# Batching the operand sums of the seven-product block multiply on the vector engine

A Trainium2 kernel in raw Bass, reviewed for correctness before it was run.

## The reference

~~~python
import numpy as np
import jax
import jax.numpy as jnp
def _softmax(x, axis=-1):
    return jax.nn.softmax(x, axis=axis)
def _gelu(x):
    return jax.nn.gelu(x, approximate=True)
def _silu(x):
    return jax.nn.silu(x)
def _sigmoid(x):
    return jax.nn.sigmoid(x)
def _layernorm(x, axis=-1, eps=1e-05):
    m = jnp.mean(x, axis=axis, keepdims=True)
    v = jnp.var(x, axis=axis, keepdims=True)
    return (x - m) / jnp.sqrt(v + eps)
def _scatter_add(tgt, idx, src, axis=0):
    return tgt.at[idx].add(src)
def _segment_sum(src, seg, n):
    return jax.ops.segment_sum(src, seg, n)
kernel_name = 'mk_adaln_ffn_d1_seqx_r4_418668'
def setup_inputs(seed: int=0):
    np.random.seed(seed)
    _w = jnp.asarray
    def _rec_inputs():
        import jax
        import jax.numpy as jnp
        _rk = jax.random.key(seed)
        x = -0.000125 + 0.9999 * jax.random.normal(jax.random.fold_in(_rk, 1), (32, 64, 1024), jnp.float32)
        _lenS = 64 - jax.random.randint(jax.random.fold_in(_rk, 7), (32,), 0, max(1, 64 // 4) + 1, jnp.int32)
        _lenS2 = 64 - jax.random.randint(jax.random.fold_in(_rk, 8), (32,), 0, max(1, 64 // 4) + 1, jnp.int32)
        itok_B_0_7 = jax.random.randint(jax.random.fold_in(_rk, 11), (32,), 0, 8, jnp.int32)
        return (x, itok_B_0_7)
    x, itok_B_0_7 = _rec_inputs()
    def _L0_cond_setup():
        import jax, jax.numpy as jnp
        import numpy as np
        TOP_K = 2
        LANG_BIAS = 5.0
        SCALING = 32.0 / 16.0
        LANGUAGE_PAD_ID = -1
        key = jax.random.key(seed)
        ks = jax.random.split(key, 6)
        B, T, D, O, E, R = (4, 512, 1024, 1024, 8, 16)
        x = jax.random.normal(ks[0], (B, T, D), dtype=jnp.float32)
        language_ids = jax.random.randint(ks[1], (B,), 0, E).astype(jnp.int64)
        W = jax.random.normal(ks[2], (O, D), dtype=jnp.float32) * (1.0 / np.sqrt(D))
        Wr = jax.random.normal(ks[3], (E, D), dtype=jnp.float32) * (1.0 / np.sqrt(D))
        A = jax.random.normal(ks[4], (E, R, D), dtype=jnp.float32) * (1.0 / np.sqrt(D))
        Bm = jax.random.normal(ks[5], (O, R), dtype=jnp.float32) * 0.0
        Bm = jnp.broadcast_to(Bm, (E, O, R)) + jax.random.normal(ks[5], (E, O, R), dtype=jnp.float32) * 0.02
        return {'x': x, 'language_ids': language_ids, 'W': W, 'Wr': Wr, 'A': A, 'B': Bm}
    _L0_cond_all = _L0_cond_setup()
    _L0_cond_in = {k: v for k, v in _L0_cond_all.items() if k in ('W', 'Wr', 'A', 'B')}
    del _L0_cond_all
    def _L0_ffn_setup():
        import jax, jax.numpy as jnp
        import numpy as np
        SCALE = 16.0 / 8.0
        key = jax.random.key(seed)
        ks = jax.random.split(key, 6)
        B, S, IN, OUT, E, R = (4, 512, 1024, 1024, 4, 8)
        x = jax.random.normal(ks[0], (B, S, IN), dtype=jnp.float32)
        W = jax.random.normal(ks[1], (OUT, IN), dtype=jnp.float32) * 0.02
        b = jax.random.normal(ks[2], (OUT,), dtype=jnp.float32) * 0.02
        A = jax.random.normal(ks[3], (E, R, IN), dtype=jnp.float32) * 0.02
        Bm = jax.random.normal(ks[4], (E, OUT, R), dtype=jnp.float32) * 0.02
        Wr = jax.random.normal(ks[5], (E, IN), dtype=jnp.float32) * 0.02
        return {'x': x, 'W': W, 'b': b, 'A': A, 'Bm': Bm, 'Wr': Wr}
    _L0_ffn_all = _L0_ffn_setup()
    _L0_ffn_in = {k: v for k, v in _L0_ffn_all.items() if k in ('W', 'b', 'A', 'Bm', 'Wr')}
    del _L0_ffn_all
    return {'x': x, 'itok_B_0_7': itok_B_0_7, 'L0_cond_W': _L0_cond_in['W'], 'L0_cond_Wr': _L0_cond_in['Wr'], 'L0_cond_A': _L0_cond_in['A'], 'L0_cond_B': _L0_cond_in['B'], 'L0_ffn_W': _L0_ffn_in['W'], 'L0_ffn_b': _L0_ffn_in['b'], 'L0_ffn_A': _L0_ffn_in['A'], 'L0_ffn_Bm': _L0_ffn_in['Bm'], 'L0_ffn_Wr': _L0_ffn_in['Wr']}
def reference(x, itok_B_0_7, L0_cond_W, L0_cond_Wr, L0_cond_A, L0_cond_B, L0_ffn_W, L0_ffn_b, L0_ffn_A, L0_ffn_Bm, L0_ffn_Wr):
    import jax
    import jax.numpy as jnp
    def _L0_cond_ref(x, language_ids, W, Wr, A, B):
        import jax, jax.numpy as jnp
        import numpy as np
        TOP_K = 2
        LANG_BIAS = 5.0
        SCALING = 32.0 / 16.0
        LANGUAGE_PAD_ID = -1
        base = jnp.einsum('btd,od->bto', x, W)
        E = Wr.shape[0]
        logits = jnp.einsum('btd,ed->bte', x.astype(jnp.float32), Wr.astype(jnp.float32))
        expert_targets = language_ids
        valid = expert_targets >= 0
        tgt = jnp.where(valid, expert_targets, 0)
        bias = jax.nn.one_hot(tgt, E, dtype=logits.dtype) * LANG_BIAS
        bias = jnp.where(valid[:, None], bias, 0.0)
        logits = logits + bias[:, None, :]
        topw, topi = jax.lax.top_k(logits, TOP_K)
        weights = jax.nn.softmax(topw, axis=-1)
        gates = jnp.sum(jax.nn.one_hot(topi, E, dtype=weights.dtype) * weights[..., None], axis=-2)
        gates = gates.astype(x.dtype)
        h = jnp.einsum('btd,erd->bter', x, A)
        lora_out = jnp.einsum('bter,bte,eor->bto', h, gates, B)
        return base + SCALING * lora_out
    def _L0_ffn_ref(x, W, b, A, Bm, Wr):
        import jax, jax.numpy as jnp
        import numpy as np
        SCALE = 16.0 / 8.0
        base_out = jnp.einsum('bsi,oi->bso', x, W) + b
        gates = jax.nn.softmax(jnp.einsum('bsi,ei->bse', x, Wr), axis=-1)
        proj_r = jnp.einsum('bsi,eri->bser', x, A)
        lora_out = jnp.einsum('bser,eor->bseo', proj_r, Bm)
        lora_mix = jnp.einsum('bse,bseo->bso', gates * SCALE, lora_out)
        return base_out + lora_mix
    x = x + _L0_ffn_ref(_L0_cond_ref(x, itok_B_0_7, L0_cond_W, L0_cond_Wr, L0_cond_A, L0_cond_B), L0_ffn_W, L0_ffn_b, L0_ffn_A, L0_ffn_Bm, L0_ffn_Wr)
    return x
_drawn_inputs = setup_inputs
def setup_inputs(seed=0):
    import zlib
    import numpy as np
    out = dict(_drawn_inputs(seed))
    spreads = {}
    factors = {'L0_cond_Wr': 6.978, 'L0_ffn_b': 3.315, 'L0_ffn_Wr': 3.433}
    for name, (base, spread) in spreads.items():
        noise = np.random.default_rng([zlib.crc32(name.encode()), seed]).standard_normal(out[name].shape)
        drawn = base * np.exp(spread * noise) if base else spread * noise
        out[name] = jnp.asarray(drawn.astype(out[name].dtype))
    for name, factor in factors.items():
        out[name] = (out[name] * factor).astype(out[name].dtype)
    return out
~~~

## The kernel before

This version passed the check below.

Parts that the change does not touch are left out, as marked.

~~~python
import concourse.bass as bass
from concourse import mybir
from contextlib import ExitStack
def adaln_ffn_kernel(nc, part_2, part_1, part_3, part_4, tokens, gate_proj, mix_rows, language, out):
    F32 = mybir.dt.float32
    F32R = mybir.dt.float32r
    I32 = mybir.dt.int32
    U32 = mybir.dt.uint32
    ALU = mybir.AluOpType
    ACT = mybir.ActivationFunctionType
    AX = mybir.AxisListType
    P = 128
    BANK = 512
    D = out.shape[1]
    KC = D // P
    HALF = KC // 2
    TILES = out.shape[0] // P
    PAIRS = TILES // 2
    E1 = 8
    ER1 = gate_proj.shape[2] - E1
    R1 = ER1 // E1
    E2 = 4
    MIX = mix_rows.shape[0]
# ... lines 24 to 26 left out
    LANG_BIAS = 5.0
    HB = part_4.shape[2]
    HZ = D // 2
    HSEC = HB - HZ
    ROWS_A = HALF * P
    MCOLS = 2 * HB
    WIDE = 354
    HTAIL = HB - WIDE
    ZT = HZ - WIDE
    GH = (ER1 + E1) // 2
    NARROW = GH + HTAIL
    GATE_AT = WIDE - GH
    SEC_AT = GH + ZT
    STORED = 3 * P
    CUT = (0, 2 * P, HB)
    WARM_UP = 7
    STEPS_F = 7 * HALF
    RING = 6
# ... lines 45 to 49 left out
    S_MADE = {S2: 2, S1: 2, S3: 3, S4: 4}
    S_NO_FIRST = {S2: 1, S1: 2, S3: 3, S4: 4}
    S_NO = {S2: 1, S3: 2, S1: 3, S4: 4}
    BANK_A, BANK_B, BANK_C, BANK_D, BANK_T, BANK_U, BANK_WARM = 3, 0, 1, 2, 4, 7, 7
    BANK_NA, BANK_NB, BANK_NC = 6, 7, 4
    FIRST_BANK = (0, 0, 1, 1)
    SECOND_BANK = (2, 3, 6, 7)
    RT_BANK = 4
    ctx = ExitStack()
    with ctx:
        def sb(name, shape, dt=F32):
            return ctx.enter_context(nc.sbuf_tensor(name, shape, dt))
        def sem(name):
            return ctx.enter_context(nc.semaphore(name))
# ... lines 64 to 68 left out
        with nc.sbuf_tensor("c_plain", [P, 4, HALF, HB], F32) as c_plain:
# ... lines 70 to 95 left out
        with nc.sbuf_tensor("bt_high", [P, KC, P], F32R) as bt_high, \
                nc.sbuf_tensor("bt_low", [P, KC, P], F32R) as bt_low:
            pass
        stage = sb("stage", [P, 2, D])
        IN_W = ROWS_A + P + HB
        with nc.sbuf_tensor("in_1", [P, HALF, IN_W], F32) as in_1, \
                nc.sbuf_tensor("in_2", [P, HALF, IN_W], F32) as in_2, \
                nc.sbuf_tensor("in_3", [P, HALF, 2 * ROWS_A + HB], F32) as in_3, \
                nc.sbuf_tensor("in_4", [P, HALF, HB], F32) as in_4, \
                nc.sbuf_tensor("a_sum", [P, HALF, ROWS_A], F32) as a_sum, \
                nc.sbuf_tensor("a_high", [P, RING, ROWS_A], F32R) as a_high, \
                nc.sbuf_tensor("a_low", [P, RING, ROWS_A], F32R) as a_low, \
                nc.sbuf_tensor("b_high", [P, RING, HB], F32R) as b_high, \
                nc.sbuf_tensor("b_low", [P, RING, HB], F32R) as b_low:
# ... lines 110 to 117 left out
        block_pair(B22, "c22", cw_high, cw_low)
        block_pair(T2, "t2", t_high, t_low)
        s_plain = sb("s_plain", [P, 4, HALF, P])
        block_pair(T1, "t1", t_high, t_low)
# ... lines 122 to 128 left out
        block_pair(B11, "c11", cw_high, cw_low)
        block_pair(T3, "t3", t_high, t_low)
        s_low = sb("s_low", [P, 4, HALF, P], F32R)
        s_high = sb("s_high", [P, 4, HALF, P], F32R)
        block_pair(B21, "c21", cw_high, cw_low)
        block_pair(T4, "t4", t_high, t_low)
        narrow = sb("narrow", [P, 2, 2, NARROW])
        sums = ctx.enter_context(nc.psum_tensor("sums", [P, 8, BANK], F32))
        ut_psum = sums[:, BANK_U, 0:2 * P].rearrange("p (t c) -> p t c", t=2)
        a11 = in_1[:, :, 0:ROWS_A]
        a12 = in_2[:, :, 0:ROWS_A]
        a21 = in_3[:, :, 0:ROWS_A]
        a22 = in_3[:, :, ROWS_A:2 * ROWS_A]
        b11 = in_1[:, :, ROWS_A:ROWS_A + HB]
        b21 = in_2[:, :, ROWS_A:ROWS_A + HB]
        b12 = in_3[:, :, 2 * ROWS_A:2 * ROWS_A + HB]
        b22 = in_4[:, :, :]
        s1 = s2 = a_sum[:, :, :]
        s4, s3 = a12, a21
        t1 = t2 = b11
        t3, t4 = b12, b21
        A_OF = {Q_P2: a12, Q_P1: a11, Q_P5: s1, Q_P3: s4, Q_P6: s2, Q_P7: s3, Q_P4: a22}
        B_OF = {Q_P2: b21, Q_P1: b11, Q_P5: t1, Q_P3: b22, Q_P6: t2, Q_P7: t3, Q_P4: t4}
        LOW_RANK = {Q_P2: HALF, Q_P1: 0, Q_P5: 0, Q_P3: HALF}
# ... lines 153 to 162 left out
        TN_ORDER = (T1, T3, T2, T4)
        here_1 = [sem(f"here_1_{k}") for k in range(HALF)]
        here_2 = [sem(f"here_2_{k}") for k in range(HALF)]
        here_3 = [sem(f"here_3_{k}") for k in range(HALF)]
        here_4 = [sem(f"here_4_{k}") for k in range(HALF)]
        here_2_first = [sem(f"here_2_first_{i}") for i in range(3)]
        gate_here = sem("gate_here")
# ... lines 170 to 182 left out
        op_split = sem("op_split")
        f_s1 = sem("f_s1")
        f_s2 = sem("f_s2")
        f_s3 = sem("f_s3")
        f_s4 = sem("f_s4")
        f_t1 = sem("f_t1")
        f_t2 = sem("f_t2")
        f_t3 = sem("f_t3")
        f_t4 = sem("f_t4")
        stepped = sem("stepped")
        upper_done = sem("upper_done")
# ... lines 194 to 342 left out
        def sync_program(sp):
# ... lines 344 to 351 left out
            for k in range(HALF):
                sp.dma_start(in_4[:, k, :], part_4[k]).then_inc(here_4[k], 16)
            sp.dma_start(gate_in, gate_proj.rearrange("p k c -> p (k c)")).then_inc(gate_here, 16)
            sp.dma_start(mix_in, mix_rows).then_inc(mix_here, 16)
# ... lines 356 to 417 left out
        def scalar_program(act):
# ... lines 419 to 424 left out
            act.wait_ge(here_2_first[0], 16)
            copy(a_high[:, 0, 2 * P:ROWS_A], a12[:, 0, 2 * P:ROWS_A]).then_inc(first_high, 1)
            act.wait_ge(here_2[0], 16)
            copy(a_high[:, 0, 0:2 * P], a12[:, 0, 0:2 * P]).then_inc(first_high, 1)
            act.wait_ge(here_2_first[2], 16)
            copy(b_high[:, 0, CUT[1]:HB], b21[:, 0, CUT[1]:HB]).then_inc(first_high, 1)
            copy(bt_high[:, HALF, :], low_rank_in[Q_P2][:, 0, :]).then_inc(first_high, 1)
            def round_step(n):
# ... lines 433 to 439 left out
                elif q == Q_P5:
                    act.wait_ge(f_s1, k + 1)
                    act.wait_ge(f_t1, k + 1)
                elif q == Q_P3:
                    act.wait_ge(f_s4, k + 1)
                    act.wait_ge(here_4[k], 16)
                elif q == Q_P6:
                    act.wait_ge(f_s2, k + 1)
                    act.wait_ge(f_t2, k + 1)
                elif q == Q_P7:
                    act.wait_ge(f_s3, k + 1)
                    act.wait_ge(f_t3, k + 1)
                else:
                    act.wait_ge(f_t4, k + 1)
                ins = copy(a_high[:, n % RING, :], A_OF[q][:, k, :])
                if n == 1:
# ... lines 456 to 520 left out
            act.wait_ge(added_out, 4)
            round_tail(C12)
            round_step(26)
            round_step(27)
            act.wait_ge(added_out, 8)
            round_tail(C22)
            act.wait_ge(op_split, STEPS_F)
            act.wait_ge(t1_made, 1)
            round_t(T1, C11)
            round_block(B22, C22)
            act.wait_ge(t2_made, 1)
            round_t(T2, C11)
            act.wait_ge(stepped, STEPS_F)
            round_s(0, S2, s_first)
            round_s(0, S1, s_first)
            act.wait_ge(added_out, 12)
            round_tail(C21)
            round_s(0, S3, s_first)
            round_s(0, S4, s_first)
            act.wait_ge(t3_made, 1)
            round_t(T3, C12)
            round_block(B21, C21)
            def round_tn(n, made):
                act.wait_ge(made, 1)
                copy(tn_high[n], narrow_of(C12 if n == T3 else C11)).then_inc(tn_rounded, 1)
            def round_next(j, n, done):
                act.wait_ge(done, j)
                round_s(j, n)
            def pair(j, first=False, second=False, last=False):
                steady = not first and not second
                if not first:
                    round_next(j, S4, p3_done)
                if second:
                    round_tn(T1, t1n_made)
                    round_tn(T3, t3n_made)
                    act.wait_ge(narrow_ready, 2)
                    round_tn(T2, t2n_made)
                if steady:
                    act.wait_ge(tails_out, j)
                    act.wait_ge(p1n_done, j - 1)
                    copy(narrow[:, 1, 0, :], narrow_bank(BANK_NA)).then_inc(r1n_read, 1)
                    act.wait_ge(p2n_done, j - 1)
                    copy(narrow[:, 0, 0, :], narrow_bank(BANK_NA)).then_inc(n11_out, 1)
                act.wait_ge(top_ready, j + 1)
                for t in range(2):
                    ins = nc.scalar.activation(pair_exp[:, t:t + 1], top[:, t, 0:1], ACT.Exp, bias=top[:, t, 1:2],
                                               scale=-1.0)
                ins.then_inc(pair_exp_ready, 1)
                if not first:
                    act.wait_ge(stored[1], 16 * j)
                act.wait_ge(p1_done, j + 1)
                copy(rows[:, 1, wide_at(0)], bank(BANK_A)).then_inc(r1_read, 1)
                if first:
                    act.wait_ge(t4_made, 1)
                    round_t(T4, C11)
                if steady and not last:
                    round_next(j + 1, S2, p6_done)
                if steady and not last:
                    act.wait_ge(p2_done, j + 1)
                    round_x(j + 1, 0)
                if steady and not last:
                    act.wait_ge(u_half_turned, j - 1)
                    copy(half_of(ut_high, 0), ut_plain_half(0)).then_inc(ut_half_high, 1)
                act.wait_ge(u_turned, j + 1)
                if steady and not last:
                    copy(half_of(ut_high, 1), ut_plain_half(1)).then_inc(ut_high_ready, 1)
                else:
                    copy(ut_high[:, :, :], ut_psum).then_inc(ut_high_ready, 1)
                if second:
                    round_tn(T4, t4n_made)
                    round_next(j + 1, S2, p6_done)
                act.wait_ge(neg_max_ready, j + 1)
                for t in range(2):
                    ins = nc.scalar.activation(y_exp[:, t, :], sec[:, t, 0:E2], ACT.Exp,
                                               bias=neg_max[:, t:t + 1], accum_out=y_sum[:, t:t + 1])
                ins.then_inc(y_exp_ready, 1)
                if not steady:
                    act.wait_ge(p2_done, j + 1)
                    round_x(j + 1, 0)
                act.wait_ge(v_turned, j + 1)
                copy(vt[2 * ER2:3 * ER2, :, :], vt_plain[0:ER2, :, :])
                copy(vt[0:ER2, :, :], vt_plain[0:ER2, :, :]).then_inc(v_rounded, 1)
                if not first and not last:
                    round_next(j + 1, S3, p7_done)
                if not steady:
                    if not first:
                        act.wait_ge(stored[0], 16 * j)
                    act.wait_ge(tails_done, j + 1)
                    copy(rows_tail, tails(GH, SEC_AT)).then_inc(tails_copied, 1)
                if not last:
                    act.wait_ge(p4_done, j + 1)
                    round_x(j + 1, 1)
                if not first:
                    act.wait_ge(stored[0], 16 * j)
                act.wait_ge(a_done, j + 1)
                copy(rows[:, 0, wide_at(0)], bank(BANK_A)).then_inc(a_out, 1)
                if first:
                    round_next(j + 1, S2, p6_done)
                    round_next(j + 1, S3, p7_done)
                if not last:
                    round_next(j + 1, S1, p5_done)
            pair(0, first=True)
            pair(1, second=True)
            with act.Fori(2, PAIRS - 1) as j:
                pair(j)
            pair(PAIRS - 1, last=True)
            act.wait_ge(a_out, PAIRS)
            act.wait_ge(tails_out, PAIRS)
            act.dma_start(out[(TILES - 2) * P:(TILES - 1) * P, stored_at(0)], rows[:, 0, stored_at(0)])\
                .then_inc(stored_a, 16)
        def vector_program(dve):
            dve.wait_ge(ident_made, 2)
            nc.vector.tensor_scalar(vt[3 * ER2:MIX, :, :], ident[3 * ER2:MIX, :].unsqueeze(1).to_broadcast([2, 2, P]),
                                    0.0, 1.0, ALU.mult, ALU.add).then_inc(ones_made, 1)
            def low_part(dst, src, high):
                return nc.vector.tensor_tensor(dst, src, as_f32(high), ALU.subtract)
            def minus(dst, a, b):
                return nc.vector.tensor_tensor(dst, a, b, ALU.subtract)
            dve.wait_ge(here_2_first[1], 16)
            nc.vector.tensor_copy(b_high[:, 0, 0:CUT[1]], b21[:, 0, 0:CUT[1]]).then_inc(first_b_high, 1)
            dve.wait_ge(first_high, 1)
            low_part(a_low[:, 0, 2 * P:ROWS_A], a12[:, 0, 2 * P:ROWS_A], a_high[:, 0, 2 * P:ROWS_A])\
                .then_inc(first_low, 1)
            dve.wait_ge(first_b_high, 1)
            low_part(b_low[:, 0, 0:CUT[1]], b21[:, 0, 0:CUT[1]], b_high[:, 0, 0:CUT[1]]).then_inc(first_low, 1)
            dve.wait_ge(first_high, 2)
            low_part(a_low[:, 0, 0:2 * P], a12[:, 0, 0:2 * P], a_high[:, 0, 0:2 * P]).then_inc(first_low, 1)
            dve.wait_ge(first_high, 3)
            low_part(b_low[:, 0, CUT[1]:HB], b21[:, 0, CUT[1]:HB], b_high[:, 0, CUT[1]:HB]).then_inc(first_low, 1)
            dve.wait_ge(first_high, 4)
            low_part(bt_low[:, HALF, :], low_rank_in[Q_P2][:, 0, :], bt_high[:, HALF, :]).then_inc(op_split, 1)
            def split_step(n):
                q, k = of_step(n)
                dve.wait_ge(op_a_high, n)
                low_part(a_low[:, n % RING, :], A_OF[q][:, k, :], a_high[:, n % RING, :])
                if q in (Q_P2, Q_P1):
                    c = LOW_RANK[q] + k
                    low_part(bt_low[:, c, :], low_rank_in[q][:, k, :], bt_high[:, c, :])
                dve.wait_ge(op_b_high, n - 1)
                low_part(b_low[:, n % RING, :], B_OF[q][:, k, :], b_high[:, n % RING, :]).then_inc(op_split, 1)
            def add_identity(c):
                diagonal = c_plain[:, c, :, :].rearrange("p k c -> p (k c)")
                first = diagonal[:, 0:(HALF - 1) * (HB + P)].rearrange("p (k c) -> p k c", c=HB + P)[:, :, 0:P]
                last = diagonal[:, (HALF - 1) * (HB + P):(HALF - 1) * (HB + P) + P]
                nc.vector.tensor_tensor(first, first, ident[:, :].unsqueeze(1).to_broadcast([P, HALF - 1, P]), ALU.add)
                return nc.vector.tensor_tensor(last, last, ident[:, :], ALU.add)
            def make_s1_t1(k):
                dve.wait_ge(here_3[k], 16)
                nc.vector.tensor_tensor(s1[:, k, :], a21[:, k, :], a22[:, k, :], ALU.add).then_inc(f_s1, 1)
                minus(t1[:, k, :], b12[:, k, :], b11[:, k, :]).then_inc(f_t1, 1)
            def make_s2(k):
                dve.wait_ge(f_s1, k + 1)
                minus(s2[:, k, :], s1[:, k, :], a11[:, k, :]).then_inc(f_s2, 1)
            def make_s4(k):
                dve.wait_ge(f_s2, k + 1)
                minus(s4[:, k, :], a12[:, k, :], s2[:, k, :]).then_inc(f_s4, 1)
            def make_t2(k):
                dve.wait_ge(here_4[k], 16)
                dve.wait_ge(f_t1, k + 1)
                minus(t2[:, k, :], b22[:, k, :], t1[:, k, :]).then_inc(f_t2, 1)
            def make_s3(k):
                dve.wait_ge(f_s1, k + 1)
                minus(s3[:, k, :], a11[:, k, :], a21[:, k, :]).then_inc(f_s3, 1)
            def make_t3(k):
                dve.wait_ge(here_4[k], 16)
                dve.wait_ge(f_t1, k + 1)
                minus(t3[:, k, :], b22[:, k, :], b12[:, k, :]).then_inc(f_t3, 1)
            def make_t4(k):
                dve.wait_ge(f_t2, k + 1)
                minus(t4[:, k, :], b21[:, k, :], t2[:, k, :]).then_inc(f_t4, 1)
            def add_out(q, c, lower, onto):
                if lower:
                    dve.wait_ge(stepped, (q + 1) * HALF)
                else:
                    dve.wait_ge(upper_done, q + 1)
                for p in range(2):
                    nc.vector.tensor_tensor(two_rows(c, lower, p), two_tiles(lower, p), two_rows(onto, lower, p),
                                            ALU.add).then_inc(added_out, 1)
            def split_x(j, odd, x=stage):
                dve.wait_ge(x_rounded[odd], j + 1)
                low_part(st_low[:, odd, :, :].rearrange("p k c -> p (k c)"), x[:, odd, :],
                         st_high[:, odd, :, :].rearrange("p k c -> p (k c)")).then_inc(x_split[odd], 1)
            def split_s(j, n, plain=s_plain, no=S_NO):
                dve.wait_ge(s_rounded, 4 * j + no[n])
                low_part(s_low[:, n, :, :], plain[:, n, :, :], s_high[:, n, :, :]).then_inc(s_split, 1)
            TAIL_ORDER = (C11, C12, C22, C21)
            def add_s(j, n, plain, x=stage):
                def block_of(odd, h):
                    return x[:, odd, h * HALF * P:(h + 1) * HALF * P]
                def s_of(n):
                    return plain[:, n, :, :].rearrange("p k c -> p (k c)")
                if n == S1:
                    if plain is s_plain:
                        dve.wait_ge(s_split, 4 * j)
                    dve.wait_ge(x_here[0], 16 * j + 16)
                    dve.wait_ge(x_here[1], 16 * j + 16)
                    nc.vector.tensor_tensor(s_of(S1), block_of(1, 0), block_of(1, 1), ALU.add).then_inc(s1_made, 1)
                elif n == S2:
                    dve.wait_ge(s1_made, j + 1)
                    minus(s_of(S2), s_of(S1), block_of(0, 0)).then_inc(s_made, 2)
                elif n == S3:
                    minus(s_of(S3), block_of(0, 0), block_of(1, 0)).then_inc(s_made, 1)
                else:
                    dve.wait_ge(s_made, 4 * j + 2)
                    minus(s_of(S4), block_of(0, 1), s_of(S2)).then_inc(s_made, 1)
            MADE = (S1, S2, S3, S4)
            def split_tail(c):
                dve.wait_ge(ct_rounded, TAIL_ORDER.index(c) + 1)
                low_part(tail_part(ct_low, c), tail_of(c), tail_part(ct_high, c)).then_inc(ct_split, 1)
            def split_block(n, c):
                dve.wait_ge(cw_rounded, n + 1)
                low_part(cw_low[n][:, :, :], wide_of(c), cw_high[n][:, :, :]).then_inc(cw_split, 1)
            def split_t(n, c):
                dve.wait_ge(t_rounded, n + 1)
                low_part(t_low[n][:, :, :], wide_of(c), t_high[n][:, :, :]).then_inc(t_split, 1)
            def make_t(dst, a, b, made):
                minus(wide_of(dst), wide_of(a), wide_of(b)).then_inc(made, 1)
            dve.wait_ge(here_2[1], 16)
            nc.vector.tensor_copy(b_high[:, 1, :], b21[:, 1, :]).then_inc(second_b_high, 1)
            dve.wait_ge(second_b_high, 1)
            low_part(b_low[:, 1, :], b21[:, 1, :], b_high[:, 1, :]).then_inc(second_b_low, 1)
            dve.wait_ge(op_a_high, 1)
            low_part(a_low[:, 1, :], a12[:, 1, :], a_high[:, 1, :])
            low_part(bt_low[:, HALF + 1, :], low_rank_in[Q_P2][:, 1, :], bt_high[:, HALF + 1, :]).then_inc(op_split, 1)
            for n in range(2, 8):
                split_step(n)
            make_s1_t1(0)
            make_s1_t1(1)
            split_step(8)
            make_s1_t1(2)
            split_step(9)
            make_s1_t1(3)
            split_step(10)
            for k in range(3):
                make_s2(k)
            make_s4(0)
            split_step(11)
            make_s2(3)
            for k in range(1, HALF):
                make_s4(k)
            make_t2(0)
            dve.wait_ge(rt_read, 1)
            dve.wait_ge(stepped, (Q_P1 + 1) * HALF)
            nc.vector.tensor_tensor(c0_sum[:, 0:CUT[1]], rt_sums(0), c0_sum[:, 0:CUT[1]], ALU.add).then_inc(c0_added, 1)
            nc.vector.tensor_tensor(c0_sum[:, CUT[1]:HB], rt_sums(1), c0_sum[:, CUT[1]:HB], ALU.add)\
                .then_inc(c0_added, 1)
            make_t2(1)
            dve.wait_ge(c0_rounded, 1)
            low_part(c0_low[:, 0, :], c0_sum, c0_high[:, 0, :]).then_inc(c0_split, 1)
            split_step(12)
            make_t2(2)
            make_t2(3)
            split_step(13)
            for k in range(HALF):
                make_s3(k)
            dve.wait_ge(gate_high, 1)
            low_part(ct_low[:, :, :, 0:GH], gate_in.rearrange("p (k h c) -> p k h c", k=KC, h=2),
                     ct_high[:, :, :, 0:GH]).then_inc(gate_split, 1)
            split_step(14)
            dve.wait_ge(copied_out, 4 * (Q_P1 + 1))
            nc.vector.tensor_tensor(c_plain[:, C11, :, :], c_plain[:, C11, :, :], c_plain[:, C21, :, :], ALU.add)\
                .then_inc(c11_made, 1)
            dve.wait_ge(c11_made, 1)
            add_identity(C11).then_inc(c11_made, 1)
            dve.wait_ge(mix_high, 1)
            dve.wait_ge(mask_made, 4)
            nc.vector.tensor_scalar(mix_in, mix_in, mix_is_low[0:MIX, 0:1], None, ALU.mult).then_inc(mix_masked, 1)
            dve.wait_ge(mix_masked, 1)
            nc.vector.scalar_tensor_tensor(out=mix[:, :], in0=as_f32(mix[:, :]), scalar=mix_sign[0:MIX, 0:1],
                                           in1=mix_in, op0=ALU.mult, op1=ALU.add).then_inc(mix_split, 1)
            split_step(15)
            for k in range(HALF):
                make_t3(k)
            dve.wait_ge(lang_here, 16)
            dve.wait_ge(expert_made, 1)
            nc.vector.tensor_copy(lang_f[:, :], lang_i[:, :]).then_inc(vec, 1)
            dve.wait_ge(vec, 1)
            nc.vector.tensor_tensor(lang_bias[:, :, :], lang_f[:, :].unsqueeze(2).to_broadcast([P, TILES, E1]),
                                    expert_no[:, :].unsqueeze(1).to_broadcast([P, TILES, E1]),
                                    ALU.is_equal).then_inc(vec, 1)
            dve.wait_ge(vec, 2)
            nc.vector.tensor_scalar(lang_bias[:, :, :], lang_bias[:, :, :], LANG_BIAS, None, ALU.mult)\
                .then_inc(vec, 1)
            VEC_START = 3
            split_tail(C11)
            split_step(16)
            for k in range(HALF):
                make_t4(k)
            for n in range(17, 20):
                split_step(n)
            dve.wait_ge(copied_out, 4 * (Q_P5 + 1))
            add_identity(C22).then_inc(ident_added, 1)
            dve.wait_ge(stepped, (Q_P3 + 1) * HALF)
            for n in MADE:
                add_s(0, n, s_first, rows)
            dve.wait_ge(c0_rounded, 2)
            low_part(c0_low[:, 1, 0:CUT[1]], rt_sums(0), c0_high[:, 1, 0:CUT[1]])
            low_part(c0_low[:, 1, CUT[1]:HB], rt_sums(1), c0_high[:, 1, CUT[1]:HB]).then_inc(c0_split, 1)
            split_step(20)
            split_x(0, 0, rows)
            split_x(0, 1, rows)
            split_step(21)
            split_step(22)
            dve.wait_ge(copied_out, 4 * (Q_P3 + 1))
            add_out(Q_P6, C12, 0, C12)
            add_out(Q_P6, C12, 1, C12)
            split_step(23)
            split_block(B11, C11)
            dve.wait_ge(added_out, 4)
            make_t(C11, C12, C11, t1_made)
            split_step(24)
            split_step(25)
            split_tail(C12)
            dve.wait_ge(ident_added, 1)
            add_out(Q_P7, C22, 0, C22)
            add_out(Q_P7, C22, 1, C22)
            split_step(26)
            split_step(27)
            split_tail(C22)
            dve.wait_ge(added_out, 8)
            make_t(C12, C22, C12, t3_made)
            split_t(T1, C11)
            make_t(C11, C22, C11, t2_made)
            split_block(B22, C22)
            add_out(Q_P4, C21, 0, C21)
            add_out(Q_P4, C21, 1, C21)
            split_s(0, S2, s_first, S_NO_FIRST)
            split_tail(C21)
            split_t(T2, C11)
            for n in (S1, S3, S4):
                split_s(0, n, s_first, S_NO_FIRST)
            dve.wait_ge(added_out, 12)
            make_t(C11, C21, C11, t4_made)
            split_t(T3, C12)
            def make_tn(dst, a, b, made):
                minus(narrow_of(dst), narrow_of(a), narrow_of(b)).then_inc(made, 1)
            def split_tn(n):
                dve.wait_ge(tn_rounded, TN_ORDER.index(n) + 1)
                low_part(tn_low[n], narrow_of(C12 if n == T3 else C11), tn_high[n]).then_inc(tn_split, 1)
            def add_sums(dst, n, onto):
                return nc.vector.tensor_tensor(dst, n, onto, ALU.add)
            STEPS = 10
            BLOCK = 32
            def turn_u(j):
                dve.wait_ge(u_ready, j + 1)
                for h in range(2):
                    for q in range(h * P // BLOCK // 2, (h + 1) * P // BLOCK // 2):
                        rows_at = slice(q * BLOCK, (q + 1) * BLOCK)
                        for i in range(P // BLOCK):
                            at = slice(i * BLOCK, (i + 1) * BLOCK)
                            ins = nc.vector.transpose(ut_plain_at(at, q * BLOCK, BLOCK), u[rows_at, :, at])
                    ins.then_inc((u_half_turned, u_turned)[h], 1)
            def pair(j, first=False, second=False, last=False):
                steady = not first and not second
                turning = steady and not last
                base = STEPS * j + VEC_START
                step = [0]
                def link(ins):
                    step[0] += 1
                    ins.then_inc(vec, 1)
                    dve.wait_ge(vec, base + step[0])
                def next_s(n):
                    if not last:
                        add_s(j + 1, n, s_plain)
                if not first:
                    split_s(j, S1)
                if steady:
                    dve.wait_ge(r1n_read, j - 1)
                    dve.wait_ge(p6n_done, j - 1)
                    add_sums(narrow[:, 0, 1, :], narrow_bank(BANK_NB), narrow[:, 1, 0, :]).then_inc(u2n_read, 1)
                if not first:
                    split_s(j, S4)
                if second:
                    dve.wait_ge(gate_again, 64)
                    make_tn(C11, C12, C11, t1n_made)
                    make_tn(C12, C22, C12, t3n_made)
                    split_tn(T1)
                    make_tn(C11, C22, C11, t2n_made)
                    split_tn(T3)
                if steady:
                    dve.wait_ge(p7n_done, j - 1)
                    add_sums(narrow[:, 1, 1, :], narrow_bank(BANK_NB), narrow[:, 1, 0, :]).then_inc(u3n_read, 1)
                    next_s(S1)
                    dve.wait_ge(u3n_read, j - 1)
                    dve.wait_ge(p5n_done, j - 1)
                    add_sums(narrow[:, 1, 1, :], narrow_bank(BANK_NC), narrow[:, 1, 1, :]).then_inc(r22n_read, 1)
                    next_s(S2)
                    dve.wait_ge(p4n_done, j - 1)
                    add_sums(narrow[:, 1, 0, :], narrow_bank(BANK_NB), narrow[:, 1, 0, :]).then_inc(n21_out, 1)
                    next_s(S3)
                    dve.wait_ge(u2n_read, j - 1)
                    dve.wait_ge(p3n_done, j - 1)
                    add_sums(narrow[:, 0, 1, :], narrow_bank(BANK_NC), narrow[:, 0, 1, :]).then_inc(n12_out, 1)
                    dve.wait_ge(n11_out, j - 1)
                    dve.wait_ge(r22n_read, j - 1)
                    dve.wait_ge(n21_out, j - 1)
                    dve.wait_ge(n12_out, j - 1)
                    gate_logits = narrow[:, :, :, GH - E1 // 2:GH]
                else:
                    dve.wait_ge(narrow_ready, j + 1)
                    gate_logits = tails(GH - E1 // 2, GH)
                link(nc.vector.tensor_tensor(
                    logits[:, :, :].rearrange("p t (h e) -> p t h e", h=2), gate_logits,
                    lang_bias[:, bass.ds(2 * j, 2), :].rearrange("p t (h e) -> p t h e", h=2), ALU.add))
                dve.sem_inc(carried, 1)
                nc.vector.max(top[:, 0, :], logits[:, 0, :])
                link(nc.vector.max(top[:, 1, :], logits[:, 1, :]))
                dve.sem_inc(carried, 1)
                nc.vector.max_index(top_at[:, 0, :], top[:, 0, :], logits[:, 0, :])
                nc.vector.max_index(top_at[:, 1, :], top[:, 1, :], logits[:, 1, :]).then_inc(top_ready, 1)
                dve.wait_ge(top_ready, j + 1)
                link(nc.vector.tensor_copy(top_at_f[:, :, :], top_at[:, :, 0:2]))
                dve.wait_ge(pair_exp_ready, j + 1)
                link(nc.vector.tensor_scalar(pair_half[:, :], pair_exp[:, :], 0.5, 0.5, ALU.mult, ALU.add))
                nc.vector.reciprocal(pair_scale[:, :], pair_half[:, :])
                nc.vector.tensor_scalar(gate_second[:, 0, :], expert_no[:, :], top_at_f[:, 0, 1:2],
                                        pair_exp[:, 0:1], ALU.is_equal, ALU.mult)
                link(nc.vector.tensor_scalar(gate_second[:, 1, :], expert_no[:, :], top_at_f[:, 1, 1:2],
                                             pair_exp[:, 1:2], ALU.is_equal, ALU.mult))
                nc.vector.scalar_tensor_tensor(out=gates[:, 0, :], in0=expert_no[:, :], scalar=top_at_f[:, 0, 0:1],
                                               in1=gate_second[:, 0, :], op0=ALU.is_equal, op1=ALU.add)
                link(nc.vector.scalar_tensor_tensor(out=gates[:, 1, :], in0=expert_no[:, :],
                                                    scalar=top_at_f[:, 1, 0:1], in1=gate_second[:, 1, :],
                                                    op0=ALU.is_equal, op1=ALU.add))
                HE = E1 // 2
                for t in range(2):
                    proj = narrow[:, t, :, 0:HE * R1] if steady else tail_of_tile(t, 0, HE * R1)
                    ins = nc.vector.scalar_tensor_tensor(
                        out=u[:, t, :].rearrange("p (h e r) -> p h e r", h=2, e=HE),
                        in0=proj.rearrange("p h (e r) -> p h e r", e=HE),
                        scalar=pair_scale[:, t:t + 1],
                        in1=gates[:, t, :].rearrange("p (h e) -> p h e", h=2).unsqueeze(3)
                            .to_broadcast([P, 2, HE, R1]),
                        op0=ALU.mult, op1=ALU.mult)
                ins.then_inc(u_ready, 1)
                if first:
                    split_block(B21, C21)
                def add_u3():
# ... lines 959 to 1067 left out
        def tensor_program(pe):
# ... lines 1069 to 1072 left out
            HH, HL, LH = range(3)
# ... lines 1074 to 1077 left out
            BEGINS = (Q_P2, Q_P1, Q_P6)
            RT_BEGINS = (Q_P2, Q_P1)
# ... lines 1080 to 1332 left out
def kernel(**inputs):
# ... lines 1334 to 1336 left out
    P = 128
    x = np.asarray(inputs["x"])
    batch, seq, D = x.shape
    KC = D // P
    H = D // 2
# ... lines 1342 to 1369 left out
    args = [nc.dram_tensor(n, a.shape, mybir.dt.from_np(a.dtype), kind="ExternalInput").ap()
            for n, a in arrays.items()]
    out = nc.dram_tensor("out", (tokens, D), mybir.dt.float32, kind="ExternalOutput").ap()
# ... lines 1373 to 1376 left out
~~~

## The change

The set-up phase multiplies two block matrices with seven products, and the vector engine forms the sums S2, S3, S4, T3 and T4 in place, one K chunk per instruction. The change lets one instruction cover several chunks: three for most of S2 and S4, and all `HALF` chunks for S3, T3 and T4. Each batched instruction waits for the highest chunk count it needs and raises its semaphore by the number of chunks it made. Consumers keep their per-chunk waits, while the vector engine pays the fixed instruction and wait cost fewer times.

~~~diff
--- before.py
+++ after.py
@@ -667,28 +667,27 @@
             def make_s1_t1(k):
                 dve.wait_ge(here_3[k], 16)
                 nc.vector.tensor_tensor(s1[:, k, :], a21[:, k, :], a22[:, k, :], ALU.add).then_inc(f_s1, 1)
                 minus(t1[:, k, :], b12[:, k, :], b11[:, k, :]).then_inc(f_t1, 1)
-            def make_s2(k):
-                dve.wait_ge(f_s1, k + 1)
-                minus(s2[:, k, :], s1[:, k, :], a11[:, k, :]).then_inc(f_s2, 1)
-            def make_s4(k):
-                dve.wait_ge(f_s2, k + 1)
-                minus(s4[:, k, :], a12[:, k, :], s2[:, k, :]).then_inc(f_s4, 1)
+            def make_s2(k, n=1):
+                dve.wait_ge(f_s1, k + n)
+                minus(s2[:, k:k + n, :], s1[:, k:k + n, :], a11[:, k:k + n, :]).then_inc(f_s2, n)
+            def make_s4(k, n=1):
+                dve.wait_ge(f_s2, k + n)
+                minus(s4[:, k:k + n, :], a12[:, k:k + n, :], s2[:, k:k + n, :]).then_inc(f_s4, n)
             def make_t2(k):
                 dve.wait_ge(here_4[k], 16)
                 dve.wait_ge(f_t1, k + 1)
                 minus(t2[:, k, :], b22[:, k, :], t1[:, k, :]).then_inc(f_t2, 1)
-            def make_s3(k):
-                dve.wait_ge(f_s1, k + 1)
-                minus(s3[:, k, :], a11[:, k, :], a21[:, k, :]).then_inc(f_s3, 1)
-            def make_t3(k):
-                dve.wait_ge(here_4[k], 16)
-                dve.wait_ge(f_t1, k + 1)
-                minus(t3[:, k, :], b22[:, k, :], b12[:, k, :]).then_inc(f_t3, 1)
-            def make_t4(k):
-                dve.wait_ge(f_t2, k + 1)
-                minus(t4[:, k, :], b21[:, k, :], t2[:, k, :]).then_inc(f_t4, 1)
+            def make_s3():
+                dve.wait_ge(f_s1, HALF)
+                minus(s3, a11, a21).then_inc(f_s3, HALF)
+            def make_t3():
+                dve.wait_ge(f_t1, HALF)
+                minus(t3, b22, b12).then_inc(f_t3, HALF)
+            def make_t4():
+                dve.wait_ge(f_t2, HALF)
+                minus(t4, b21, t2).then_inc(f_t4, HALF)
             def add_out(q, c, lower, onto):
                 if lower:
                     dve.wait_ge(stepped, (q + 1) * HALF)
                 else:
@@ -750,15 +749,13 @@
             make_s1_t1(2)
             split_step(9)
             make_s1_t1(3)
             split_step(10)
-            for k in range(3):
-                make_s2(k)
+            make_s2(0, 3)
             make_s4(0)
             split_step(11)
             make_s2(3)
-            for k in range(1, HALF):
-                make_s4(k)
+            make_s4(1, 3)
             make_t2(0)
             dve.wait_ge(rt_read, 1)
             dve.wait_ge(stepped, (Q_P1 + 1) * HALF)
             nc.vector.tensor_tensor(c0_sum[:, 0:CUT[1]], rt_sums(0), c0_sum[:, 0:CUT[1]], ALU.add).then_inc(c0_added, 1)
@@ -770,10 +767,9 @@
             split_step(12)
             make_t2(2)
             make_t2(3)
             split_step(13)
-            for k in range(HALF):
-                make_s3(k)
+            make_s3()
             dve.wait_ge(gate_high, 1)
             low_part(ct_low[:, :, :, 0:GH], gate_in.rearrange("p (k h c) -> p k h c", k=KC, h=2),
                      ct_high[:, :, :, 0:GH]).then_inc(gate_split, 1)
             split_step(14)
@@ -788,10 +784,9 @@
             dve.wait_ge(mix_masked, 1)
             nc.vector.scalar_tensor_tensor(out=mix[:, :], in0=as_f32(mix[:, :]), scalar=mix_sign[0:MIX, 0:1],
                                            in1=mix_in, op0=ALU.mult, op1=ALU.add).then_inc(mix_split, 1)
             split_step(15)
-            for k in range(HALF):
-                make_t3(k)
+            make_t3()
             dve.wait_ge(lang_here, 16)
             dve.wait_ge(expert_made, 1)
             nc.vector.tensor_copy(lang_f[:, :], lang_i[:, :]).then_inc(vec, 1)
             dve.wait_ge(vec, 1)
@@ -803,10 +798,9 @@
                 .then_inc(vec, 1)
             VEC_START = 3
             split_tail(C11)
             split_step(16)
-            for k in range(HALF):
-                make_t4(k)
+            make_t4()
             for n in range(17, 20):
                 split_step(n)
             dve.wait_ge(copied_out, 4 * (Q_P5 + 1))
             add_identity(C22).then_inc(ident_added, 1)
~~~

## The check

The check is the build for the chip, then a run in the instruction-level simulator with its race detector on. The run must end, and the outputs must be finite and agree with the reference within bounds. The ways it can end:

A. it passes
B. a data race: two accesses to the same memory (SBUF, PSUM or DRAM) that nothing orders, a PSUM bank conflict among them
C. a semaphore race: a wait that different increments can meet, or an increment or clear that is not ordered with a wait and can change what the wait sees
D. deadlock or hang: instructions wait on each other for ever, whether the build finds the cycle, the simulator stops, or the run times out
E. NaN or inf turns up in an output or on the way
F. wrong values: finite, but they differ from the reference by more than the check allows
G. a read of memory that was never written or still holds another tile's data, or an access out of bounds
H. the build refuses the kernel: no space, an operand or instruction that the hardware rules do not allow, or a check of the builder such as low-precision accumulation
I. the chip stops the program with an error

## The review, before the run

With D = 1024, KC is 8 and `HALF` is 4. Steps 8..11 belong to P5, 12..15 to P3, 16..19 to P6, 20..23 to P7 and 24..27 to P4.

**S2 over S1 (in place in `a_sum`).** This is the riskiest overwrite. `make_s2(0, 3)` destroys s1[0..2], which ScalarE reads in steps 8..10 and VectorE reads in `split_step(8..10)`. The call still stands after `split_step(10)`, whose `dve.wait_ge(op_a_high, n)` proves ScalarE's copies are done. VectorE's own reads come earlier in its queue. Chunk 3 is still untouched until `split_step(11)` has run, because `make_s2(3)` remains a separate call. A batch of four would have destroyed s1[3] early; this one does not. The wait `f_s1 >= 3` is met, since all four `make_s1_t1` calls precede it.

**S4 over A12.** `make_s4(0)` waits for `f_s2 >= 1`, and the count goes from 0 to 3 when the batch completes. `make_s4(1, 3)` waits for `f_s2 >= 4`, which is 3 from the batch plus 1 from `make_s2(3)`. The slice is 1:4, so no chunk is missed or done twice. P2's reads of A12 ended at step 3.

**S3 over A21.** `make_s3` waits for `f_s1 >= 4`, so all S1 reads of A21 are over. Chunks of A11 arrived before steps 4..7, and the `op_a_high` waits carry that to VectorE. Chunks of A21 were awaited directly by `dve.wait_ge(here_3[k], 16)`.

**T3 over B12.** The `here_4[k]` waits are gone from `make_t3`, and this place deserves the least trust. `make_t3()` reads all of b22. However, `make_t2(0)` through `make_t2(3)` each execute `dve.wait_ge(here_4[k], 16)` on the same engine, and all four precede `split_step(13)`. `make_t3()` comes after `split_step(15)`. All four DMAs are therefore already ordered before it. `f_t1 >= 4` covers T1's reads of B12.

**T4 over B21.** `f_t2 >= 4` is reached at `make_t2(3)`. P2's reads of B21 ended with step 3. T2 stays in B11 until P6 has used it, and T4 only reads it.

**Semaphore totals.** `f_s2` gets 3+1, `f_s4` gets 1+3, and `f_s3`, `f_t3` and `f_t4` get 4 each. ScalarE waits for k+1, at most 4. Every total matches the old one, and all increments come from VectorE in order. Increments above 1 on a VectorE instruction already exist in `.then_inc(s_made, 2)`. A threshold is reached only when the whole batch is done, so consumers start later and never earlier.

**Deadlock.** Delaying the first chunk could only hurt if the batch needed a later ScalarE step. S3, T3 and T4 wait only on earlier VectorE counts. Step 13 needs `f_s4 >= 2`, given by `make_s4(1, 3)` before VectorE reaches any wait on later steps. No cycle appears.

**Reused storage.** Later tensors share the bytes of `in_1`..`in_4`. Each batch stands where its loop stood, so no input lives longer. Nothing signals earlier.

**Reads of results.** The `split_step` reads of S4, S3, T3 and T4 are ordered through ScalarE: it waits on `f_*`, then raises `op_a_high` or `op_b_high`, which VectorE awaits.

**Shapes.** Operands are [128, n, 512] or [128, 4, HB], with partitions in dim 0 and two free dims. The `c_plain[:, C11, :, :]` sum already uses that form. The strides differ between inputs but the element order matches. In-place operands coincide exactly, and fp32 tensor_tensor has no mode that splits one tensor over both ports, as the Trainium skill's VectorE page explains. PSUM is untouched.

**Numerics.** Each element is the same subtraction of the same fp32 values, so the results should not change.

Chances: A 94%, B 2%, C 1%, D 1%, E 0.3%, F 0.7%, G 0.3%, H 0.6%, I 0.1%.

Forecast: A

## The result

The version failed with a data race.

~~~text
RaceCondition: Single-core race (core 0)
WRITE(a_sum) without proper synchronization with prior op READ(a_sum) which is DVE instruction #38, but this WRITE is only synchronized with DVE instructions through #37.
Prior Instruction I-615 : DVE TensorTensor wait:S[op_a_high]>=9 out=[dt.float32r@a_low_set+1536:[[3072, 128], [1, 512]]] in=[dt.float32@a_sum_set+512:[[2048, 128], [1, 512]], dt.float32@a_high_set+1536:[[3072, 128], [1, 512]]] op=AluOpType.subtract 
Current Instruction I-626 : DVE TensorTensor out=[dt.float32@a_sum_set:[[2048, 128], [1, 1536]]] in=[dt.float32@a_sum_set:[[2048, 128], [1, 1536]], dt.float32@in_1_set:[[4680, 128], [1170, 3], [1, 512]]] op=AluOpType.subtract  update:S[f_s2]+=3
~~~

## The repair

A later version passed the same check. Against the failing version:

~~~diff
--- before.py
+++ after.py
@@ -662,28 +662,29 @@
                 diagonal = c_plain[:, c, :, :].rearrange("p k c -> p (k c)")
                 first = diagonal[:, 0:(HALF - 1) * (HB + P)].rearrange("p (k c) -> p k c", c=HB + P)[:, :, 0:P]
                 last = diagonal[:, (HALF - 1) * (HB + P):(HALF - 1) * (HB + P) + P]
                 nc.vector.tensor_tensor(first, first, ident[:, :].unsqueeze(1).to_broadcast([P, HALF - 1, P]), ALU.add)
                 return nc.vector.tensor_tensor(last, last, ident[:, :], ALU.add)
             def make_s1_t1(k):
                 dve.wait_ge(here_3[k], 16)
                 nc.vector.tensor_tensor(s1[:, k, :], a21[:, k, :], a22[:, k, :], ALU.add).then_inc(f_s1, 1)
                 minus(t1[:, k, :], b12[:, k, :], b11[:, k, :]).then_inc(f_t1, 1)
-            def make_s2(k, n=1):
-                dve.wait_ge(f_s1, k + n)
-                minus(s2[:, k:k + n, :], s1[:, k:k + n, :], a11[:, k:k + n, :]).then_inc(f_s2, n)
+            def make_s2(k):
+                dve.wait_ge(f_s1, k + 1)
+                minus(s2[:, k, :], s1[:, k, :], a11[:, k, :]).then_inc(f_s2, 1)
             def make_s4(k, n=1):
                 dve.wait_ge(f_s2, k + n)
                 minus(s4[:, k:k + n, :], a12[:, k:k + n, :], s2[:, k:k + n, :]).then_inc(f_s4, n)
-            def make_t2(k):
-                dve.wait_ge(here_4[k], 16)
-                dve.wait_ge(f_t1, k + 1)
-                minus(t2[:, k, :], b22[:, k, :], t1[:, k, :]).then_inc(f_t2, 1)
+            def make_t2(k, n=1):
+                for i in range(k, k + n):
+                    dve.wait_ge(here_4[i], 16)
+                dve.wait_ge(f_t1, k + n)
+                minus(t2[:, k:k + n, :], b22[:, k:k + n, :], t1[:, k:k + n, :]).then_inc(f_t2, n)
             def make_s3():
                 dve.wait_ge(f_s1, HALF)
                 minus(s3, a11, a21).then_inc(f_s3, HALF)
             def make_t3():
                 dve.wait_ge(f_t1, HALF)
                 minus(t3, b22, b12).then_inc(f_t3, HALF)
             def make_t4():
                 dve.wait_ge(f_t2, HALF)
                 minus(t4, b21, t2).then_inc(f_t4, HALF)
@@ -744,35 +745,35 @@
             for n in range(2, 8):
                 split_step(n)
             make_s1_t1(0)
             make_s1_t1(1)
             split_step(8)
             make_s1_t1(2)
             split_step(9)
             make_s1_t1(3)
             split_step(10)
-            make_s2(0, 3)
+            for k in range(3):
+                make_s2(k)
             make_s4(0)
             split_step(11)
             make_s2(3)
             make_s4(1, 3)
             make_t2(0)
             dve.wait_ge(rt_read, 1)
             dve.wait_ge(stepped, (Q_P1 + 1) * HALF)
             nc.vector.tensor_tensor(c0_sum[:, 0:CUT[1]], rt_sums(0), c0_sum[:, 0:CUT[1]], ALU.add).then_inc(c0_added, 1)
             nc.vector.tensor_tensor(c0_sum[:, CUT[1]:HB], rt_sums(1), c0_sum[:, CUT[1]:HB], ALU.add)\
                 .then_inc(c0_added, 1)
             make_t2(1)
             dve.wait_ge(c0_rounded, 1)
             low_part(c0_low[:, 0, :], c0_sum, c0_high[:, 0, :]).then_inc(c0_split, 1)
             split_step(12)
-            make_t2(2)
-            make_t2(3)
+            make_t2(2, 2)
             split_step(13)
             make_s3()
             dve.wait_ge(gate_high, 1)
             low_part(ct_low[:, :, :, 0:GH], gate_in.rearrange("p (k h c) -> p k h c", k=KC, h=2),
                      ct_high[:, :, :, 0:GH]).then_inc(gate_split, 1)
             split_step(14)
             dve.wait_ge(copied_out, 4 * (Q_P1 + 1))
             nc.vector.tensor_tensor(c_plain[:, C11, :, :], c_plain[:, C11, :, :], c_plain[:, C21, :, :], ALU.add)\
                 .then_inc(c11_made, 1)
~~~

## Which parts matter

Each of these was run through the same check:

- only the part of the repair at lines 677 to 680 (from `def make_t2(k):`) of the failing version: failed with a data race, as before
- only the part of the repair at lines 753 to 753 (from `make_s2(0, 3)`) of the failing version: passed the check

## Why

**The fault.** `make_s2(0, 3)` writes chunks 0, 1 and 2 of `a_sum` with one instruction. Vector-engine reads of chunks 1 and 2 are still unconfirmed by any semaphore wait that the vector engine has made. The race is DVE against DVE, a write after a read on one engine.

**Which instructions.** Counting compute instructions in `vector_program` from 1, without the waits, gives this:

- the code up to step 1 is #1 to #11
- `split_step(2)` to `split_step(7)`, three each, are #12 to #29
- `make_s1_t1(0)` and `make_s1_t1(1)` are #30 to #33
- `split_step(8)` is #34 and #35
- `make_s1_t1(2)` is #36 and #37
- `split_step(9)` is #38 and #39
- `make_s1_t1(3)` is #40 and #41
- `split_step(10)` is #42 and #43
- the batch is #44

The tool's prior read is #38. Its `wait:S[op_a_high]>=9`, its output in ring slot 9 % 6 = 3 (offset 1536) and its input `a_sum_set+512` all fit the `a_low` subtraction of `split_step(9)`, which reads chunk 1.

**Why the ordering ends at #37.** The furthest news the vector engine has of its own progress comes through `dve.wait_ge(op_a_high, n)` with n = 10. Before its copy for step 10, ScalarE waited for `f_s1` and `f_t1` at k + 1 = 3. The third `f_t1` increment is on #37. The batch's own wait, `f_s1` at 3, reaches only #36. So #38 is not covered, as the message says. By the same count #42, which reads chunk 2, is not covered either; the tool names only #38.

**Why the old loop passed.** Its calls for chunks 1 and 2 had no better wait: `f_s1` at 2 and at 3. What differs is the footprint. Each old write had the same start and the same 512-element run as the earlier read. The batch is `[1, 1536]` from offset 0 and meets the read at a different place in its stream. The likely reading is that the checker accepts an unsignalled same-engine overwrite when the two patterns coincide. The exact rule is not shown.

**The repair.** The runs of parts decide. Putting back

`for k in range(3):`
`    make_s2(k)`

in place of `make_s2(0, 3)` passed alone. The new `def make_t2` alone failed as before; its default n = 1 leaves the calls as they were. The batching of chunks 2 and 3 of T2 and the simpler `make_s2` signature have nothing to do with the fault. The batched S3, T3, T4 and `make_s4(1, 3)` stayed in the passing run and are innocent.

The repair adds no wait. It returns to the overwrite form that the checker accepted before, so it does not create a semaphore ordering for #38.

A repair that might keep the batch is `dve.wait_ge(op_split, 11)` before it. `op_split` rises once per step, so steps 0 to 10 give 11, and the eleventh increment is on #43. This was not run.

## On a chip

Harm looks unlikely but is not excluded. The Trainium skill's PSUM page says the queue is strict FIFO, and its VectorE page reports that one intervening DVE operation removed the stale read it measured, and here at least one instruction stands between each read and the batch. Those measurements are of reads after writes, not of a write after a read, so nothing shown settles this case.

## The review in hindsight

The review chose the right place as "the riskiest overwrite" and then closed it with the wrong step: "VectorE's own reads come earlier in its queue." Queue position was taken as ordering without asking which semaphore showed those reads finished. The same paragraph used `op_a_high` only to show that ScalarE's copies were done. Followed one step further, that wait shows how far the vector engine itself is confirmed: step 10 rests on `f_t1` at 3, raised in `make_s1_t1(2)`, which stands before `split_step(9)`.

The code gave a warning. The vector engine waits on its own semaphores in many places, as in `dve.wait_ge(f_s1, k + n)` and `dve.wait_ge(first_b_high, 1)`.

The review also said that in-place operands coincide exactly. That holds inside the batched instruction, but not between the batch and the earlier one-chunk reads. It gave "least trust" to the dropped `here_4` waits, whose removal was sound, and B only 2%. Why the old loop passed could not be read from the code with certainty; the missing wait shows in the printed lines, though parts of `round_step` are left out.

## What to carry to other kernels

When several in-place updates are merged into one instruction, list every earlier read of the whole merged range, those by the same engine included. For each, find the semaphore wait or explicit drain that confirms it, because this checker did not accept queue order here. That a chunk-by-chunk version passed does not show that a wait exists: here the small overwrites passed with no more ordering than the batch had.
